# A change to a kernel

A Trainium2 kernel in Tile for eight cores. Each change is traced through the code before it is run; then its result is given, and at the end why.

## The inputs

From the reference program:

~~~python
kernel_name = 'mk_seq_preln_d1_jaxref_r8_9fd931'
~~~

The reference program's inputs, by name, type and shape, before any split over the cores:

~~~text
L0_attn_x: bfloat16 [16, 256, 128]
L0_attn_W_kv: bfloat16 [128, 32]
L0_attn_g_kv: bfloat16 [32]
L0_attn_W_kdec: bfloat16 [32, 128]
L0_attn_W_vdec: bfloat16 [32, 128]
L0_attn_W_q: bfloat16 [128, 64]
L0_attn_W_qdec: bfloat16 [64, 128]
L0_attn_W_krope: bfloat16 [128, 512]
L0_attn_W_qrope: bfloat16 [64, 512]
L0_attn_W_o: bfloat16 [128, 128]
L0_ffn_phi_w: bfloat16 [2048, 128]
L0_ffn_phi_b: bfloat16 [2048]
L0_ffn_expert_w: bfloat16 [64, 128, 128]
L0_ffn_expert_b: bfloat16 [64, 128]
~~~

## The kernel

This version passes the check below. Parts that the changes do not touch are left out, as marked.

~~~python
from contextlib import ExitStack
import numpy as np
import ml_dtypes
import concourse.bass as bass
from concourse import mybir
AF = mybir.ActivationFunctionType
ALU = mybir.AluOpType
AX = mybir.AxisListType
F32 = mybir.dt.float32
BF = mybir.dt.bfloat16
def input_shard_spec():
    return {}
def _rope_np():
    inv = 1.0 / 10000.0 ** (np.arange(0, 32, 2, dtype=np.float32) / 32)
    fr = np.outer(np.arange(256, dtype=np.float32), inv)
    emb = np.concatenate([fr, fr], -1)
    return np.cos(emb).astype(np.float32), np.sin(emb).astype(np.float32)
def slow_path(tc, nc, ins, outs):
    x2 = ins["L0_attn_x"].rearrange("b t d -> (b t) d")
    o2 = outs[0].rearrange("b t d -> (b t) d")
    cos, sin = _rope_np()
    mask = np.zeros((128, 2, 256), np.float32)
# ... lines 23 to 28 left out
    x1d = nc.dram_tensor("slow_x1", [4096, 128], F32)
    with tc.sbuf_pool(name="slow_c", bufs=1) as cp, tc.sbuf_pool(name="slow_w", bufs=1) as wp, \
            tc.psum_pool(name="slow_p", bufs=2) as pp:
        dma = nc.sync.dma_start
        ident = cp.tile([128, 128], BF, name="s_ident")
        dma(out=ident[:], in_=d_id[:])
        cs = cp.tile([32, 2, 256], F32, name="s_cs")
        dma(out=cs[:], in_=d_cs[:])
        mk = cp.tile([128, 2, 256], F32, name="s_mk")
        dma(out=mk[:], in_=d_mask[:])
        W = {}
        for k, shp in (("W_kv", [128, 32]), ("W_q", [128, 64]), ("W_kdec", [32, 128]), ("W_vdec", [32, 128]),
                       ("W_qdec", [64, 128]), ("W_krope", [128, 512]), ("W_qrope", [64, 512]), ("W_o", [128, 128])):
            W[k] = cp.tile(shp, BF, name="s_" + k)
            dma(out=W[k][:], in_=ins["L0_attn_" + k][:, :])
        g = cp.tile([128, 32], BF, name="s_g")
        dma(out=g[:], in_=ins["L0_attn_g_kv"][:].unsqueeze(0).to_broadcast([128, 32]))
        for k, rows in (("W_krope", 128), ("W_qrope", 64)):
            r = cp.tile([rows, 16, 2, 16], BF, name="s_rot" + k)
# ... lines 48 to 51 left out
        eps5 = cp.tile([128, 1], F32, name="s_eps5")
        nc.vector.memset(eps5[:], 1e-5)
        eps6 = cp.tile([128, 1], F32, name="s_eps6")
        nc.vector.memset(eps6[:], 1e-6)
        def rstd_of(var, eps, shape, tag):
            t = wp.tile(shape, F32, name="s_rs" + tag)
            nc.scalar.activation(out=t[:], in_=var, func=AF.Ln, bias=eps[:])
            nc.scalar.activation(out=t[:], in_=t[:], func=AF.Exp, scale=-0.5)
            return t
        def norm(src, dst, tag, clip=False):
            st = wp.tile([128, 6], F32, name="s_st" + tag)
            mv = wp.tile([128, 2], F32, name="s_mv" + tag)
            nc.vector.bn_stats(out=st[:], in_=src)
            nc.vector.bn_aggr(out=mv[:], in_=st[:])
            rs = rstd_of(mv[:, 1:2], eps5, [128, 1], tag)
            nc.vector.tensor_scalar(out=dst, in0=src, scalar1=mv[:, 0:1], scalar2=rs[:], op0=ALU.subtract, op1=ALU.mult)
        def tp(dst, src, rows=128, cols=128):
            ps = pp.tile([128, 128], BF, name="s_tp")
            nc.tensor.transpose(ps[:cols, :rows], src, ident[:rows, :rows])
            nc.vector.tensor_copy(out=dst, in_=ps[:cols, :rows])
        sc = 1.0 / np.sqrt(np.float32(40.0))
        with tc.For_i(0, 16, 1) as b:
            xs = wp.tile([128, 2, 128], BF, name="s_x")
            dma(out=xs[:], in_=x2[bass.ds(b * 256, 256), :].rearrange("(t p) d -> p t d", p=128))
            xn = wp.tile([128, 2, 128], BF, name="s_xn")
            xnT = wp.tile([128, 256], BF, name="s_xnT")
# ... lines 78 to 80 left out
            kvn = wp.tile([128, 2, 32], BF, name="s_kvn")
            kvT = wp.tile([32, 256], BF, name="s_kvT")
            vv = wp.tile([128, 2, 128], BF, name="s_v")
            for t in range(2):
                ps = pp.tile([128, 512], F32, name="s_mm")
                nc.tensor.matmul(ps[:, :32], lhsT=xnT[:, t * 128:(t + 1) * 128], rhs=W["W_kv"][:], start=True, stop=True)
                sq = wp.tile([128, 32], F32, name="s_sq")
                ss = wp.tile([128, 1], F32, name="s_ss")
                kc = wp.tile([128, 32], F32, name="s_kc")
# ... lines 90 to 96 left out
                ps2 = pp.tile([128, 512], F32, name="s_mm")
                nc.tensor.matmul(ps2[:, :128], lhsT=kvT[:, t * 128:(t + 1) * 128], rhs=W["W_vdec"][:], start=True, stop=True)
                nc.vector.tensor_copy(out=vv[:, t, :], in_=ps2[:, :128])
            qcT = wp.tile([64, 256], BF, name="s_qcT")
            ps = pp.tile([128, 512], F32, name="s_mm")
            nc.tensor.matmul(ps[:64, :256], lhsT=W["W_q"][:], rhs=xnT[:], start=True, stop=True)
            nc.vector.tensor_copy(out=qcT[:], in_=ps[:64, :256])
            ao = wp.tile([128, 2, 128], BF, name="s_ao")
            with tc.For_i(0, 16, 1) as h:
                hr = bass.ds(h * 32, 32)
                hc = bass.ds(h * 8, 8)
                rr = []
                for nm, src, wk, wc in (("q", qcT, "W_qrope", "W_qdec"), ("k", xnT, "W_krope", "W_kdec")):
                    ps = pp.tile([128, 512], F32, name="s_mm")
                    nc.tensor.matmul(ps[:32, :256], lhsT=W[wk][:, hr], rhs=src[:], start=True, stop=True)
                    nc.tensor.matmul(ps[:32, 256:], lhsT=W["rot" + wk][:].rearrange("p h a b -> p (h a b)")[:, hr], rhs=src[:], start=True, stop=True)
                    t1 = wp.tile([32, 256], F32, name="s_t1")
                    t2 = wp.tile([32, 256], F32, name="s_t2")
                    ro = wp.tile([32, 256], BF, name="s_ro" + nm)
# ... lines 116 to 118 left out
                    ps2 = pp.tile([128, 512], F32, name="s_mm")
                    nc.tensor.matmul(ps2[:8, :256], lhsT=W[wc][:, hc], rhs=(src if nm == "q" else kvT)[:], start=True, stop=True)
                    co = wp.tile([8, 256], BF, name="s_co" + nm)
                    nc.vector.tensor_copy(out=co[:], in_=ps2[:8, :256])
                    rr.append((ro, co))
                (qr, qc), (kr, kc) = rr
                P = wp.tile([128, 2, 256], BF, name="s_P")
                l = wp.tile([128, 2], F32, name="s_l")
                for qt in range(2):
                    qs = slice(qt * 128, qt * 128 + 128)
                    ps = pp.tile([128, 512], F32, name="s_mm")
                    nc.tensor.matmul(ps[:, :256], lhsT=qr[:, qs], rhs=kr[:], start=True, stop=False)
                    nc.tensor.matmul(ps[:, :256], lhsT=qc[:, qs], rhs=kc[:], start=False, stop=True)
                    sm = wp.tile([128, 256], F32, name="s_sm")
                    mx = wp.tile([128, 1], F32, name="s_mx")
                    nc.vector.tensor_tensor(out=sm[:], in0=ps[:, :256], in1=mk[:, qt, :], op=ALU.add)
                    nc.vector.tensor_reduce(out=mx[:], in_=sm[:], axis=AX.X, op=ALU.max)
                    nc.vector.tensor_scalar(out=mx[:], in0=mx[:], scalar1=-float(sc), scalar2=None, op0=ALU.mult)
                    nc.scalar.activation(out=P[:, qt, :], in_=sm[:], func=AF.Exp, bias=mx[:], scale=float(sc), accum_out=l[:, qt:qt + 1])
                nc.vector.reciprocal(out=l[:], in_=l[:])
                PT = wp.tile([128, 2, 256], BF, name="s_PT")
# ... lines 140 to 142 left out
                for qt in range(2):
                    ps = pp.tile([128, 512], F32, name="s_mm")
# ... lines 145 to 147 left out
            for t in range(2):
                aoT = wp.tile([128, 128], BF, name="s_aoT")
                tp(aoT[:], ao[:, t, :])
                ps = pp.tile([128, 512], F32, name="s_mm")
                nc.tensor.matmul(ps[:, :128], lhsT=aoT[:], rhs=W["W_o"][:], start=True, stop=True)
                x1 = wp.tile([128, 128], F32, name="s_x1")
                nc.vector.tensor_tensor(out=x1[:], in0=ps[:, :128], in1=xs[:, t, :], op=ALU.add)
                dma(out=x1d[bass.ds(b * 256 + t * 128, 128), :], in_=x1[:])
        phiT = cp.tile([128, 2048], BF, name="s_phiT")
        for j in range(16):
            ph = wp.tile([128, 128], BF, name="s_ph")
            dma(out=ph[:], in_=ins["L0_ffn_phi_w"][j * 128:(j + 1) * 128, :])
            tp(phiT[:, j * 128:(j + 1) * 128], ph[:])
        brow = cp.tile([1, 2048], BF, name="s_brow")
        dma(out=brow[:], in_=ins["L0_ffn_phi_b"][:].unsqueeze(0))
        ones = cp.tile([1, 128], BF, name="s_ones")
        nc.vector.memset(ones[:], 1.0)
        acc = cp.tile([128, 16, 128], F32, name="s_acc")
        nc.vector.memset(acc[:], 0.0)
        Yt = cp.tile([128, 16, 128], BF, name="s_Yt")
        def logits(i, by_slot):
            x1 = wp.tile([128, 128], F32, name="f_x1")
            dma(out=x1[:], in_=x1d[bass.ds(i * 128, 128), :])
            xn = wp.tile([128, 128], BF, name="f_xn")
            norm(x1[:], xn[:], "f")
            xT = wp.tile([128, 128], BF, name="f_xT")
            tp(xT[:], xn[:])
            L = wp.tile([128, 2048], F32, name="f_L")
            for c in range(4):
                ps = pp.tile([128, 512], F32, name="s_mm")
                nc.tensor.matmul(ps[:], lhsT=xT[:], rhs=phiT[:, c * 512:(c + 1) * 512], start=True, stop=False)
                nc.tensor.matmul(ps[:], lhsT=ones[:], rhs=brow[:, c * 512:(c + 1) * 512], start=False, stop=True)
                nc.vector.tensor_copy(out=L[:, c * 512:(c + 1) * 512], in_=ps[:])
            if by_slot:
                view = lambda t: t[:].rearrange("p (n s) -> p s n", n=64)
                G, N = 32, 64
            else:
                view = lambda t: t[:].rearrange("p (n s) -> p n s", n=64)
                G, N = 64, 32
            m = wp.tile([128, G], F32, name="f_m")
            nc.vector.tensor_reduce(out=m[:], in_=view(L), axis=AX.X, op=ALU.max)
            nc.vector.tensor_tensor(out=view(L), in0=view(L), in1=m[:].unsqueeze(2).to_broadcast([128, G, N]), op=ALU.subtract)
            nc.scalar.activation(out=L[:], in_=L[:], func=AF.Exp)
            nc.vector.tensor_reduce(out=m[:], in_=view(L), axis=AX.X, op=ALU.add)
            nc.vector.reciprocal(out=m[:], in_=m[:])
            D = wp.tile([128, 2048], BF, name="f_D")
            nc.vector.tensor_tensor(out=view(D), in0=view(L), in1=m[:].unsqueeze(2).to_broadcast([128, G, N]), op=ALU.mult)
            return x1, xn, D
        with tc.For_i(0, 32, 1) as i:
            _, xn, D = logits(i, False)
            for c in range(4):
                ps = pp.tile([128, 512], F32, name="s_mm")
                for k in range(4):
                    j = 4 * c + k
                    nc.tensor.matmul(ps[:, k * 128:(k + 1) * 128], lhsT=D[:, j * 128:(j + 1) * 128], rhs=xn[:], start=True, stop=True)
                a = acc[:, 4 * c:4 * c + 4, :].rearrange("p a b -> p (a b)")
                nc.vector.tensor_tensor(out=a, in0=a, in1=ps[:], op=ALU.add)
        with tc.For_i(0, 16, 1) as j:
            a = acc[:].rearrange("p j d -> p (j d)")[:, bass.ds(j * 128, 128)]
            nc.vector.tensor_scalar(out=a, in0=a, scalar1=-33000.0, scalar2=65000.0, op0=ALU.max, op1=ALU.min)
            z = wp.tile([128, 128], F32, name="m_z")
            norm(a, z[:], "m")
            zt = wp.tile([128, 128], BF, name="m_zt")
            nc.scalar.activation(out=zt[:], in_=z[:], func=AF.Tanh)
            zT = wp.tile([128, 128], BF, name="m_zT")
            tp(zT[:], zt[:])
            we = wp.tile([128, 4, 128], BF, name="m_we")
            dma(out=we[:], in_=ins["L0_ffn_expert_w"][bass.ds(j * 4, 4)].rearrange("n d h -> d n h"))
            bb = wp.tile([128, 128], BF, name="m_bb")
            for k in range(4):
                dma(out=bb[32 * k:32 * k + 32, :], in_=ins["L0_ffn_expert_b"][bass.ds(j * 4 + k, 1), :].to_broadcast([32, 128]))
            ps = pp.tile([128, 512], F32, name="s_mm")
            for k in range(4):
                nc.tensor.matmul(ps[32 * k:32 * k + 32, :128], lhsT=zT[:, 32 * k:32 * k + 32], rhs=we[:, k, :], start=True, stop=True, tile_position=(0, 32 * k))
            nc.vector.tensor_tensor(out=Yt[:].rearrange("p j d -> p (j d)")[:, bass.ds(j * 128, 128)], in0=ps[:, :128], in1=bb[:], op=ALU.add)
        with tc.For_i(0, 32, 1) as i:
            x1, _, C = logits(i, True)
            CT = wp.tile([128, 16, 128], BF, name="f_CT")
            for j in range(16):
                tp(CT[:, j, :], C[:, j * 128:(j + 1) * 128])
            ps = pp.tile([128, 512], F32, name="s_mm")
            for j in range(16):
                nc.tensor.matmul(ps[:, :128], lhsT=CT[:, j, :], rhs=Yt[:, j, :], start=j == 0, stop=j == 15)
            ob = wp.tile([128, 128], BF, name="f_o")
            nc.vector.tensor_tensor(out=ob[:], in0=ps[:, :128], in1=x1[:], op=ALU.add)
            dma(out=o2[bass.ds(i * 128, 128), :], in_=ob[:])
from concourse.libnrt import PhysicalAddress
from concourse.kernels.custom_comms.operand import get_peer_info
PE, ACT, DVE, POOL, SP = (mybir.EngineType.PE, mybir.EngineType.Activation, mybir.EngineType.DVE,
                          mybir.EngineType.Pool, mybir.EngineType.SP)
GROUPS = [list(range(8))]
HEAT = 3
LIM_LO, LIM_HI = float(2.0 ** -57), float(2.0 ** 57)
COMB = 0
ACT_R = ((1, 2), (1, 3))
POOL_D = ((0, 0), (1, 0), (1, 1))
def _consts():
    P = np.arange(128)
    cos, sin = _rope_np()
    ident = np.eye(128, dtype=np.float32)
    sel_c = (P[:, None] // 8 == P[None, :] // 8).astype(np.float32)
    ones = np.full((128, 128), 1.0 / 128, np.float32)
    sel_r = (P[:, None] // 8 == np.arange(16)[None, :]).astype(np.float32)
    one = np.ones((128, 32), np.float32)
    cent = (ident - ones).astype(np.float32)
    pack = np.concatenate([ident, cos.T[P % 32], sin.T[P % 32], cent, sel_c, ones, sel_r, one], 1)
    return pack.astype(ml_dtypes.bfloat16), None
def fast_path(tc, nc, ins, outs):
    x2 = ins["L0_attn_x"].rearrange("b t d -> (b t) d")
    o2 = outs[0].rearrange("b t d -> (b t) d")
    pack, _ = _consts()
    d_pack = nc.inline_tensor(pack, name="c_pack")
    SC = float(1.0 / np.sqrt(np.float32(40.0)))
    with ExitStack() as st:
        cp = st.enter_context(tc.sbuf_pool(name="cp", bufs=1))
        wp = st.enter_context(tc.sbuf_pool(name="wp", bufs=3))
        pa = st.enter_context(tc.psum_pool(name="pa", bufs=2))
        po = st.enter_context(tc.psum_pool(name="po", bufs=1))
        pb = st.enter_context(tc.psum_pool(name="pb", bufs=1))
        pr = st.enter_context(tc.psum_pool(name="pr", bufs=2))
        def A():
            return pa.tile([128, 2, 512], F32, name="A")
        def R(dt=F32):
            return pr.tile([128, 512 if dt == F32 else 1024], dt, name="R")
        def B(dt=F32):
            return pb.tile([128, 512 if dt == F32 else 1024], dt, name="B")
        def O():
            return po.tile([128, 512], F32, name="O")
        pid = nc.sync.partition_id()
        nc.scalar.preload_act_table_set("natural_log_exp_and_others")
        xa = cp.tile([128, 2, 2, 128], BF, name="xa")
        nc.sync.dma_start(out=xa[:], in_=x2[bass.ds(pid * 512, 512), :].rearrange("(b p t) d -> p b t d", b=2, t=2))
        ct = cp.tile([128, pack.shape[1]], BF, name="ct")
        nc.scalar.dma_start(out=ct[:, 0:640], in_=d_pack[:, 0:640])
        ident = ct[:, 0:128]
        cst = ct[:, 128:640].rearrange("p (a t) -> p a t", a=2)
        cent, selC, onesm, selR, one = ct[:, 640:768], ct[:, 768:896], ct[:, 896:1024], ct[:, 1024:1040], ct[:, 1040:1072]
        W = {}
        def loadw(k, shp, eng):
            W[k] = cp.tile(shp, BF, name="w_" + k)
            eng.dma_start(out=W[k][:], in_=ins["L0_attn_" + k][:, :])
        loadw("W_krope", [128, 512], nc.gpsimd)
        W["W_qrope"] = cp.tile([128, 512], BF, name="w_qrope")
        nc.gpsimd.memset(W["W_qrope"][64:128, :], 0.0)
        nc.scalar.dma_start(out=W["W_qrope"][0:64, :], in_=ins["L0_attn_W_qrope"][:, :])
        W["W_q"] = cp.tile([128, 128], BF, name="w_q")
# ... lines 294 to 298 left out
        gcol = cp.tile([32, 1], BF, name="gcol")
# ... lines 300 to 302 left out
        phin = cp.tile([128, 16, 128], BF, name="phin")
        nc.sync.dma_start(out=phin[:], in_=ins["L0_ffn_phi_w"].rearrange("(p s) d -> p s d", s=16))
        bnat = cp.tile([128, 16], BF, name="bnat")
        nc.sync.dma_start(out=bnat[:], in_=ins["L0_ffn_phi_b"].rearrange("(p s) -> p s", s=16))
        ph2 = cp.tile([128, 16, 128], BF, name="ph2")
        loadw("W_o", [128, 128], nc.sync)
        we = cp.tile([128, 8, 128], BF, name="we")
        nc.sync.dma_start(out=we[:], in_=ins["L0_ffn_expert_w"][bass.ds(pid * 8, 8)].rearrange("n d h -> d n h"))
        be = cp.tile([1, 1024], BF, name="be")
        nc.sync.dma_start(out=be[:], in_=ins["L0_ffn_expert_b"].rearrange("n h -> (n h)")[bass.ds(pid * 1024, 1024)].unsqueeze(0))
        warm = cp.tile([128, 512], BF, name="warm")
        nc.vector.memset(warm[:], 0.0)
        hb = [None]
        def heat(n, dep=None):
            for _ in range(n):
                r = warm[:] if dep is None else dep
                nc.tensor.matmul(hb[0][:, 0:r.shape[-1]], lhsT=warm[0:r.shape[0], 0:128], rhs=r, start=True, stop=True)
        eps5 = cp.tile([128, 1], F32, name="eps5")
        nc.vector.memset(eps5[:], 1e-5)
        one1 = cp.tile([128, 1], F32, name="one1")
        nc.vector.memset(one1[:], 1.0)
        keep = cp.tile([128, 1], F32, name="keep")
        put = cp.tile([128, 1], F32, name="put")
# ... lines 326 to 328 left out
        zero = cp.tile([1, 512], BF, name="zero")
        nc.vector.memset(zero[:], 0.0)
        eps6 = cp.tile([128, 1], F32, name="eps6")
        nc.vector.memset(eps6[:], 1e-6)
        oa = [cp.tile([128, 7, 256 + 2 * b], BF, name="oa%d" % b) for b in range(2)]
        ob = [cp.tile([128, 256 + 2 * b], BF, name="ob%d" % b) for b in range(2)]
# ... lines 335 to 337 left out
        kpad = cp.tile([32, 4, 4, 4, 8], BF, name="kpad")
        nc.vector.memset(kpad[:], 0.0)
        rall = cp.tile([128, 1344], BF, name="rall")
        def rstd_of(out, var, eps, scale=1.0):
            nc.scalar.activation(out=out, in_=var, func=AF.Ln, bias=eps, scale=scale)
            nc.scalar.activation(out=out, in_=out, func=AF.Exp, scale=-0.5)
        def stats(n, src, tag):
            mv = wp.tile([128, n, 2], F32, name="mv" + tag)
            s6 = [wp.tile([128, 6], F32, name="s6" + tag, bufs=4) for t in range(n)]
            for t in range(n):
                nc.vector.bn_stats(out=s6[t][:], in_=src(t))
            for t in range(n):
                nc.vector.bn_aggr(out=mv[:, t, :], in_=s6[t][:])
            rs = wp.tile([128, n], F32, name="rs" + tag)
            rstd_of(rs[:], mv[:, :, 1], eps5[:])
            return rs, mv
        def normalise(n, src, dst, rs, mv):
            for t in range(n):
                nc.vector.tensor_scalar(out=dst(t), in0=src(t), scalar1=mv[:, t, 0:1], scalar2=rs[:, t:t + 1],
                                        op0=ALU.subtract, op1=ALU.mult)
        x1 = cp.tile([128, 2, 2, 128], F32, name="x1")
        xn2 = cp.tile([128, 2, 2, 128], BF, name="xn2")
        xn2T = cp.tile([128, 2, 256], BF, name="xn2T")
        xn = cp.tile([128, 4, 128], BF, name="xn")
        xnT = cp.tile([128, 512], BF, name="xnT")
        qcT = cp.tile([128, 512], BF, name="qcT")
        kvT = cp.tile([32, 512], BF, name="kvT")
        va = [cp.tile([128, 2, 16, 9], BF, name="va%d" % b) for b in range(2)]
        kcm = [cp.tile([128, 4, 256], BF, name="kcm%d" % b) for b in range(2)]
        qc = [cp.tile([128, 256], BF, name="qc%d" % b) for b in range(2)]
        phiT = cp.tile([128, 16, 16, 8], BF, name="phiT")
        phf = phiT[:].rearrange("d q p r -> d (q p r)")
        Dh = [[cp.tile([128, 1024], BF, name="D%d%d" % (h, i)) for i in range(4)] for h in range(2)]
        CT = cp.tile([128, 16, 512], BF, name="CT")
        rcv = [cp.tile([128, 8, 128], BF, name="rcv%d" % h) for h in range(2)]
        snd = [cp.tile([128, 8, 128], BF, name="snd%d" % h) for h in range(2)]
        qd = cp.tile([128, 4, 4, 8], BF, name="permq")
        nc.gpsimd.memset(qd[64:128], 0.0)
        qdf = qd[:].rearrange("p j v c -> p (j v c)")
        gf = cp.tile([32, 1], F32, name="gf")
        def rot(k, rows, eng):
            r = cp.tile([rows, 16, 2, 16], BF, name="rot" + k)
            v = W[k][:].rearrange("p (h a b) -> p h a b", h=16, a=2)
            eng.tensor_scalar(out=r[:, :, 0, :], in0=v[:, :, 1, :], scalar1=-1.0, scalar2=None, op0=ALU.mult)
            eng.tensor_copy(out=r[:, :, 1, :], in_=v[:, :, 0, :])
            W["r" + k] = r[:].rearrange("p h a b -> p (h a b)")
        def phi_sub(c, eng):
            s4 = slice(4 * c, 4 * c + 4)
            eng.tensor_tensor(out=ph2[:, s4], in0=phin[:, s4], in1=phin[:, s4, 0:1].to_broadcast([128, 4, 128]), op=ALU.subtract)
            eng.tensor_copy(out=ph2[:, s4, 0], in_=bnat[:, s4])
        def phi_tp(c):
            tps = B(BF)
            for k in range(4):
                nc.tensor.transpose(tps[:, k * 128:(k + 1) * 128], ph2[:, 4 * c + k, :], ident)
            o = phiT[:, :, 4 * c:4 * c + 4, :].rearrange("d q p r -> d p r q")
            i_ = tps[:, 0:512].rearrange("d (p r q) -> d p r q", p=4, r=8)
            (nc.vector.tensor_copy if c % 2 else nc.scalar.copy)(out=o, in_=i_)
        rope_t, pend = {}, []
        def flush():
            while pend:
                eng, d, tm = pend.pop()
                eng.tensor_tensor(out=d[:], in0=tm[:, 0, :], in1=tm[:, 1, :], op=ALU.add)
        def half(n, late=False):
            b, v, isq = n // 8, (n % 8) // 2, n % 2
            src, wk = (qcT, "W_qrope") if isq else (xnT, "W_krope")
            ps = R()[:].rearrange("p (a t) -> p a t", a=2)
            r = src[:, b * 256:b * 256 + 256]
            nc.tensor.matmul(ps[:, 0, :], lhsT=W[wk][:, v * 128:(v + 1) * 128], rhs=r, start=True, stop=True)
            nc.tensor.matmul(ps[:, 1, :], lhsT=W["r" + wk][:, v * 128:(v + 1) * 128], rhs=r, start=True, stop=True)
            tm = wp.tile([128, 2, 256], BF, name="ropet", bufs=4)
            def rest():
                nc.vector.tensor_tensor(out=tm[:], in0=ps, in1=cst, op=ALU.mult)
                flush()
                d = cp.tile([128, 256], BF, name="rope%d" % n)
                rope_t[n] = d
                if not isq and n > 6:
                    nc.gpsimd.tensor_tensor(out=d[:], in0=tm[:, 0, :], in1=tm[:, 1, :], op=ALU.add)
                else:
                    pend.append((nc.vector, d, tm))
            if late:
                return rest
            rest()
        kpf = kpad[:].rearrange("p u j v c -> p u (j v c)")
        def content_k(b, c):
            ps = B()
            for v in range(2):
                nc.tensor.matmul(ps[:, v * 256:v * 256 + 256], lhsT=kpf[:, 2 * c + v, :], rhs=kvT[:, b * 256:b * 256 + 256], start=True, stop=True)
            nc.scalar.copy(out=kcm[b][:, 2 * c:2 * c + 2].rearrange("p v t -> p (v t)"), in_=ps[:])
        def content_qv(b):
            ps = B()
            nc.tensor.matmul(ps[:, 0:256], lhsT=qdf, rhs=qcT[:, b * 256:b * 256 + 256], start=True, stop=True)
            for t in range(2):
                nc.tensor.matmul(ps[:, 256 + t * 128:384 + t * 128], lhsT=kvT[:, b * 256 + t * 128:b * 256 + t * 128 + 128], rhs=W["W_vdec"][:], start=True, stop=True)
            nc.scalar.copy(out=qc[b][:], in_=ps[:, 0:256])
            nc.scalar.copy(out=va[b][:, :, :, 0:8], in_=ps[:, 256:512].rearrange("p (t h c) -> p t h c", t=2, h=16))
        pts, o4s = {}, {}
        def scores(v):
            b, u = v // 4, v % 4
            kr, qr = rope_t[2 * v], rope_t[2 * v + 1]
            tls = [A(), A()]
            for _ in range(HEAT if v else 0):
                nc.tensor.matmul(tls[0][:, 0, 0:256], lhsT=warm[:, 0:128], rhs=warm[:, 0:256], start=True, stop=True)
            for ks, qs, os_ in ((slice(0, 128), slice(0, 256), slice(0, 256)), (slice(128, 256), slice(128, 256), slice(256, 384))):
                for part, src_k, src_q in ((0, kr, qr), (1, kcm[b][:, u], qc[b])):
                    for j in range(4):
                        rr = slice(32 * j, 32 * j + 32)
                        nc.tensor.matmul(tls[j // 2][:, j % 2, os_], lhsT=src_k[rr, ks], rhs=src_q[rr, qs], start=part == 0,
                                         stop=part == 1, tile_position=(32 * j, 0))
            pts[v] = []
            for i in range(2):
                pt = wp.tile([128, 2, 384], BF, name="pt", bufs=4)
                nc.scalar.activation(out=pt[:], in_=tls[i][:, :, 0:384], func=AF.Exp, scale=SC)
                dg = pt[:].rearrange("p h (x q) -> p h x q", x=3)[:, :, 0::2, :]
                nc.gpsimd.affine_select(out=dg, in_=dg, pattern=[[0, 2], [0, 2], [1, 128]], compare_op=ALU.is_ge,
                                        fill=0.0, base=0, channel_multiplier=-1)
                pts[v].append(pt)
        def values(v):
            b, u = v // 4, v % 4
            if u == 0:
                o4s[b] = O()[:, 0:288].rearrange("p (t h c) -> p t h c", t=2, h=16)
            o4, pp_ = o4s[b], pts.pop(v)
            for j in range(4):
                h = 4 * u + j
                q = pp_[j // 2][:, j % 2, :]
                nc.tensor.matmul(o4[:, 1, h, :], lhsT=q[:, 128:256], rhs=va[b][:, 0, h, :], start=True, stop=False)
                nc.tensor.matmul(o4[:, 1, h, :], lhsT=q[:, 256:384], rhs=va[b][:, 1, h, :], start=False, stop=True)
                nc.tensor.matmul(o4[:, 0, h, :], lhsT=q[:, 0:128], rhs=va[b][:, 0, h, :], start=True, stop=True)
        def chain2(b):
            o4 = o4s[b]
            rl = wp.tile([128, 2, 16], F32, name="rl")
            nc.vector.reciprocal(out=rl[:], in_=o4[:, :, :, 8])
            ao = wp.tile([128, 2, 16, 8], BF, name="ao")
            nc.vector.tensor_tensor(out=ao[:], in0=o4[:, :, :, 0:8], in1=rl[:].unsqueeze(3).to_broadcast([128, 2, 16, 8]), op=ALU.mult)
            yield
            nc.gpsimd.tensor_copy(out=rall[:, 32 * b:32 * b + 32], in_=rl[:].rearrange("p t h -> p (t h)"))
            tps = (B if b else R)(BF)
            for t in range(2):
                nc.tensor.transpose(tps[:, t * 128:(t + 1) * 128], ao[:, t].rearrange("p h c -> p (h c)"), ident)
            yield
            aoT = wp.tile([128, 256], BF, name="aoT")
            nc.vector.tensor_copy(out=aoT[:], in_=tps[:, 0:256])
            yield
            wps = (B if b else R)()
            av = aoT[:].rearrange("p (k t) -> p t k", t=2)
            for t in range(2):
                nc.tensor.matmul(wps[:, t * 128:(t + 1) * 128], lhsT=av[:, t, :], rhs=W["W_o"][:], start=True, stop=True)
            yield
            nc.vector.tensor_tensor(out=x1[:, b], in0=wps[:, 0:256].rearrange("p (t d) -> p t d", t=2), in1=xa[:, b], op=ALU.add)
            yield
            rs, mv = stats(2, lambda t: x1[:, b, t, :], "2")
            yield
            normalise(2, lambda t: x1[:, b, t, :], lambda t: xn2[:, b, t, :], rs, mv)
            yield
            tps = (B if b else R)(BF)
            for t in range(2):
                nc.tensor.transpose(tps[:, t * 128:(t + 1) * 128], xn2[:, b, t, :], ident)
            yield
            nc.vector.tensor_scalar(out=xn2T[:, b, :], in0=tps[:, 0:256], scalar1=keep[:], scalar2=put[:], op0=ALU.mult, op1=ALU.add)
        Es, sms = {}, {}
        def logits(h, i):
            ps = A()
            lhsT = xn2T[:, i // 2, (i % 2) * 128:(i % 2) * 128 + 128]
            for k in range(2):
                o = (2 * h + k) * 512
                nc.tensor.matmul(ps[:, k, :], lhsT=lhsT, rhs=phf[:, o:o + 512], start=True, stop=True)
            sms[h, i] = ps
        def expo(h, i):
            E = wp.tile([128, 1024], BF, name="E", bufs=5)
            nc.scalar.activation(out=E[:], in_=sms[h, i][:].rearrange("p a c -> p (a c)"), func=AF.Exp)
            Es[h, i] = E
        def fold(h, i):
            e3 = Es[h, i][:].rearrange("p (e a r) -> p e a r", e=4, r=8)
            s1 = wp.tile([128, 4, 16, 8], BF, name="s1")
            nc.vector.tensor_tensor(out=s1[:], in0=e3[:, :, 0:16, :], in1=e3[:, :, 16:32, :], op=ALU.add)
            sms[h, i] = s1
        def sums(h, i):
            s1 = sms[h, i]
            sm = O()
            for a in range(16):
                nc.tensor.matmul(sm[:, 0:32], lhsT=ident, rhs=s1[:, :, a, :], start=a == 0, stop=a == 15)
            sms[h, i] = sm
        def recip(h, i):
            rb, sm = rall[:, 64 + 128 * h + 32 * i:96 + 128 * h + 32 * i], sms.pop((h, i))
            if (h, i) in ACT_R:
                ln = wp.tile([128, 32], F32, name="lnd")[:]
                nc.scalar.activation(out=ln, in_=sm[:, 0:32], func=AF.Ln)
                nc.scalar.activation(out=rb, in_=ln, func=AF.Exp, scale=-1.0)
                return
            with nc.allow_low_precision(reason="the reciprocals multiply bf16 exps"):
                nc.vector.reciprocal(out=rb, in_=sm[:, 0:32])
        def scale(h, i):
            e3 = Es.pop((h, i))[:].rearrange("p (e a r) -> p e a r", e=4, r=8)
            rb = rall[:, 64 + 128 * h + 32 * i:96 + 128 * h + 32 * i].rearrange("p (e r) -> p e r", e=4)
            (nc.gpsimd if (h, i) in POOL_D else nc.vector).tensor_tensor(out=Dh[h][i][:].rearrange("p (e a r) -> p e a r", e=4, r=8), in0=e3,
                                    in1=rb.unsqueeze(2).to_broadcast([128, 4, 32, 8]), op=ALU.mult)
        xps_, xcnt = {}, {}
        def xtilde(h, i):
            if h not in xps_:
                xps_[h], xcnt[h] = [B()[:], A()[:, 0]] if h else [R()[:], R()[:]], 0
            xcnt[h] += 1
            for q in range(8):
                nc.tensor.matmul(xps_[h][q // 4][:, (q % 4) * 128:(q % 4) * 128 + 128], lhsT=Dh[h][i][:, q * 128:q * 128 + 128],
                                 rhs=xn2[:, i // 2, i % 2, :], start=xcnt[h] == 1 and q % 4 == 0, stop=xcnt[h] == 4, skip_group_check=True)
        def evict(h):
            nc.scalar.copy(out=snd[h][:, 0:4].rearrange("p q d -> p (q d)"), in_=xps_[h][0][:, :])
            nc.vector.tensor_copy(out=snd[h][:, 4:8].rearrange("p q d -> p (q d)"), in_=xps_[h][1][:, :])
        def combine(b, g):
            cols = slice(b * 256, b * 256 + 256)
            ps = A()
            for k in range(4):
                nc.tensor.matmul(ps[:, k // 2, (k % 2) * 256:(k % 2) * 256 + 256],
                                 lhsT=phiT[:, 4 * g + k].rearrange("d p r -> d (p r)"), rhs=xn2T[:, b, :], start=True, stop=True)
            def exps(*halves):
                for a in halves or (0, 1):
                    nc.scalar.activation(out=CT[:, 4 * g + 2 * a:4 * g + 2 * a + 2, cols], in_=ps[:, a].rearrange("p (k t) -> p k t", k=2), func=AF.Exp)
            return exps
        sps_ = {}
        def combine_sum(b, lo, hi):
            if lo == 0:
                sps_[b] = R()
            for q in range(lo, hi):
                nc.tensor.matmul(sps_[b][:, (q % 2) * 256:(q % 2) * 256 + 256], lhsT=selC, rhs=CT[:, q, b * 256:b * 256 + 256],
                                 start=q == 0, stop=q >= 14, skip_group_check=True)
        def combine_rec(b):
            ln = wp.tile([128, 512], F32, name="lnc")[:]
            nc.scalar.activation(out=ln, in_=sps_[b][:], func=AF.Ln)
            yield
            nc.scalar.activation(out=rall[:, 320 + 512 * b:832 + 512 * b], in_=ln, func=AF.Exp, scale=-1.0)
        def combine_mul(b, *es):
            cols = slice(b * 256, b * 256 + 256)
            rc = rall[:, 320 + 512 * b:832 + 512 * b].rearrange("p (a t) -> p a t", a=2)
            for e in es:
                v = CT[:, 4 * e:4 * e + 4, cols].rearrange("p (e a) t -> p e a t", a=2)
                (nc.gpsimd if b and e == 3 else nc.vector).tensor_tensor(out=v, in0=v, in1=rc.unsqueeze(1).to_broadcast([128, 2, 2, 256]), op=ALU.mult)
        order = st.enter_context(ExitStack())
        order.enter_context(tc.manual_schedule(engines={PE, ACT, DVE, POOL}))
        hb[0] = B()
        heat(10)
        for b in range(2):
            nc.gpsimd.memset(va[b][:, :, :, 8:9], 1.0)
# ... lines 578 to 581 left out
        nc.gpsimd.tensor_copy(out=qd[0:64], in_=W["W_qdec"][:].rearrange("p (v j c) -> p j v c", v=4, j=4))
        phi_sub(0, nc.gpsimd)
        phi_sub(1, nc.gpsimd)
        st1 = [stats(2, lambda t: xa[:, b, t, :], "1%d" % b) for b in range(2)]
        normalise(2, lambda t: xa[:, 0, t, :], lambda t: xn[:, t, :], *st1[0])
        rot("W_krope", 128, nc.vector)
        def transposed(b):
            tps = R(BF)
            for t in range(2):
                nc.tensor.transpose(tps[:, t * 128:(t + 1) * 128], xn[:, 2 * b + t, :], ident)
            nc.scalar.copy(out=xnT[:, b * 256:b * 256 + 256].rearrange("d (p t) -> d t p", t=2),
                           in_=tps[:, 0:256].rearrange("d (t p) -> d t p", t=2))
        lat = {}
        def latents(b):
            lat[b] = ps = O()
            nc.tensor.matmul(ps[:, 0:256], lhsT=W["W_q"][:], rhs=xnT[:, b * 256:b * 256 + 256], start=True, stop=True)
            for t in range(2):
                nc.tensor.matmul(ps[:, 256 + 32 * t:288 + 32 * t], lhsT=xnT[:, b * 256 + t * 128:b * 256 + t * 128 + 128], rhs=W["W_kv"][:], start=True, stop=True)
            junk = cp.tile([128, 2, 32], F32, name="junk%d" % b)
            nc.scalar.activation(out=junk[:].rearrange("p a c -> p (a c)"), in_=ps[:, 256:320], func=AF.Square)
            nc.scalar.copy(out=qcT[:, b * 256:b * 256 + 256], in_=ps[:, 0:256])
            ss = cp.tile([128, 2], F32, name="ss%d" % b)
            nc.vector.tensor_reduce(out=ss[:], in_=junk[:], axis=AX.X, op=ALU.add)
            lat[b] = ps, ss
        def kv_norm(b):
            ps, ss = lat[b]
            rs = cp.tile([128, 2], F32, name="rskv%d" % b)
            rstd_of(rs[:], ss[:], eps6[:], 1.0 / 32)
            kvn = cp.tile([128, 2, 32], BF, name="kvn%d" % b)
            nc.vector.tensor_tensor(out=kvn[:], in0=ps[:, 256:320].rearrange("p (t c) -> p t c", t=2),
                                    in1=rs[:].unsqueeze(2).to_broadcast([128, 2, 32]), op=ALU.mult)
            tp2 = po.tile([128, 1024], BF, name="O")
            for t in range(2):
                nc.tensor.transpose(tp2[:32, t * 128:(t + 1) * 128], kvn[:, t, :], ident)
            if b:
                nc.vector.tensor_scalar(out=kvT[:, 256:512], in0=tp2[:32, 0:256], scalar1=gf[:], scalar2=None, op0=ALU.mult)
            else:
                nc.scalar.activation(out=kvT[:, 0:256], in_=tp2[:32, 0:256], func=AF.Copy, scale=gf[:])
        transposed(0)
        heat(1)
        latents(0)
        half(0)
        heat(1)
        cq = A()
        nc.tensor.matmul(cq[:, 0, 0:256], lhsT=qdf, rhs=qcT[:, 0:256], start=True, stop=True)
        h1 = half(1, True)
        heat(1)
        nc.scalar.copy(out=qc[0][:], in_=cq[:, 0, 0:256])
        kv_norm(0)
        h1()
        flush()
        heat(1)
        half(2)
        ck = B()
        for v in range(2):
            nc.tensor.matmul(ck[:, v * 256:v * 256 + 256], lhsT=kpf[:, v, :], rhs=kvT[:, 0:256], start=True, stop=True)
        nc.scalar.copy(out=kcm[0][:, 0], in_=ck[:, 0:256])
        for t in range(2):
            nc.tensor.matmul(cq[:, 1, t * 128:t * 128 + 128], lhsT=kvT[:, t * 128:t * 128 + 128], rhs=W["W_vdec"][:], start=True, stop=True)
        nc.scalar.copy(out=va[0][:, :, :, 0:8], in_=cq[:, 1, 0:256].rearrange("p (t h c) -> p t h c", t=2, h=16))
        nc.scalar.copy(out=kcm[0][:, 1], in_=ck[:, 256:512])
        h3 = half(3, True)
        scores(0)
        h3()
        flush()
        normalise(2, lambda t: xa[:, 1, t, :], lambda t: xn[:, 2 + t, :], *st1[1])
        hb[0] = B()
        heat(2)
        transposed(1)
        scores(1)
        latents(1)
        kv_norm(1)
        content_k(0, 1)
        units = [(0, 0), (0, 1), (1, 0), (1, 1), (0, 2), (0, 3), (1, 2), (1, 3)]
        ch = iter(())
        def step(n):
            for _ in range(n):
                next(ch, None)
        for v in range(9):
            if v < 6:
                half(2 * v + 4)
                half(2 * v + 5)
            if v == 5:
                flush()
            if v == 6:
                step(1)
            if v == 7:
                step(9)
            if v < 2:
                content_k(1, v)
            if v == 2:
                content_qv(1)
            if v in (1, 2):
                phi_sub(v + 1, nc.vector)
            if 3 <= v < 7:
                phi_tp(v - 3)
            if v == 6:
                hb[0] = R()
                heat(2)
            if v == 7:
                hb[0] = B()
                heat(2)
            if v:
                values(v - 1)
            if v == 8:
                logits(*units[1])
            if 0 < v < 7:
                scores(v + 1)
            if v == 4:
                ch = chain2(0)
            step({4: 1, 5: 4, 6: 2}.get(v, 0))
            if v == 7:
                logits(*units[0])
                expo(*units[0])
        order.close()
        with tc.collective(replica_groups=GROUPS, shared_outs=[r[:] for r in rcv], sems=2, stream="x") as cc:
            incs = []
            def send(h):
                incs.append(cc.remote_dma_broadcast_einops(rcv[h][:].rearrange("p q d -> p (q d)"), snd[h][:].rearrange("p q d -> p (q d)"),
                                                           remote_sem=cc.sems[h], rearrange="R (p S) f -> S (p R) f"))
            order.enter_context(tc.manual_schedule(engines={PE, ACT, DVE}))
            ch, U = chain2(1), units
            expo(*U[1])
            step(1)
            fold(*U[0])
            step(1)
            logits(*U[2])
            expo(*U[2])
            step(1)
            fold(*U[1])
            step(1)
            sums(*U[0])
            logits(*U[3])
            step(2)
            expo(*U[3])
            recip(*U[0])
            scale(*U[0])
            sums(*U[1])
            fold(*U[2])
            c0 = combine(0, 0)
            c0()
            step(1)
            recip(*U[1])
            step(1)
            sums(*U[2])
            step(1)
            logits(*U[4])
            expo(*U[4])
            recip(*U[2])
            scale(*U[2])
            fold(*U[3])
            scale(*U[1])
            logits(*U[5])
            expo(*U[5])
            sums(*U[3])
            recip(*U[3])
            scale(*U[3])
            xtilde(*U[0])
            fold(*U[4])
# ... lines 741 to 744 left out
            recip(*U[4])
            scale(*U[4])
            logits(*U[7])
            expo(*U[7])
# ... lines 749 to 755 left out
            fold(*U[7])
            scale(*U[5])
            xtilde(*U[4])
            scale(*U[6])
            sums(*U[7])
            recip(*U[7])
            scale(*U[7])
            xtilde(*U[5])
            evict(0)
# ... lines 765 to 785 left out
        xc = cp.tile([128, 256], BF, name="xc")
        nc.vector.tensor_scalar(out=xc[:], in0=xps[:, 0:256], scalar1=-33000.0, scalar2=65000.0, op0=ALU.max, op1=ALU.min)
        rec0 = combine_rec(0)
        next(rec0)
        c11 = combine(1, 1)
        mps = O()
        nc.tensor.matmul(mps[:, 0:256], lhsT=cent, rhs=xc[:], start=True, stop=True)
        xq = cp.tile([128, 256], BF, name="xq")
        nc.scalar.activation(out=xq[:], in_=mps[:, 0:256], func=AF.Square)
        c11(0)
        hb[0] = R()
        heat(1)
        xm = cp.tile([128, 256], F32, name="xm")
        vps = B()
        nc.tensor.matmul(vps[:, 0:256], lhsT=onesm, rhs=xq[:], start=True, stop=True)
        rz = cp.tile([128, 256], F32, name="rz")
        rstd_of(rz[:], vps[:, 0:256], eps5[:])
        next(rec0, None)
        c2 = combine(1, 2)
        nc.vector.tensor_tensor(out=xm[:], in0=mps[:, 0:256], in1=rz[:], op=ALU.mult)
        zt = cp.tile([128, 256], BF, name="zt")
        nc.scalar.activation(out=rz[:], in_=xm[:], func=AF.Exp, scale=-2.0)
        nc.scalar.activation(out=rz[:], in_=rz[:], func=AF.Ln, bias=one1[:])
        nc.scalar.activation(out=rz[:], in_=rz[:], func=AF.Exp, scale=-1.0)
        c11(1)
        c2(0)
# ... lines 812 to 814 left out
        def clip(lo, hi):
            cl = wp.tile([128, 512], BF, name="cl")[:, 0:hi - lo]
            nc.vector.tensor_scalar(out=cl, in0=rall[:, lo:hi], scalar1=LIM_LO, scalar2=LIM_HI, op0=ALU.max, op1=ALU.min)
            nc.vector.tensor_tensor(out=cl, in0=rall[:, lo:hi], in1=cl, op=ALU.is_equal)
            chk.append(cl)
        def count(cnt, k):
            nc.tensor.matmul(cnt[0:1, 0:chk[k].shape[-1]], lhsT=one[:, 0:1], rhs=chk[k], start=k == 0, stop=k == 2, skip_group_check=True)
        combine_sum(1, 0, 6)
        yps = [O(), B()]
        for k in range(2):
            nc.tensor.matmul(yps[k][:32, :], lhsT=one[0:1, :], rhs=be[:, k * 512:(k + 1) * 512], start=True, stop=False, skip_group_check=True)
        heat(2)
        for e in range(8):
            nc.tensor.matmul(yps[e // 4][:32, (e % 4) * 128:(e % 4) * 128 + 128], lhsT=zt[:, 32 * e:32 * e + 32], rhs=we[:, e, :], start=False, stop=True, skip_group_check=True)
        yv = cp.tile([32, 2, 512], BF, name="yv")
# ... lines 830 to 838 left out
        for _ in combine_rec(1):
# ... lines 840 to 843 left out
        ya = cp.tile([128, 2, 1024], BF, name="ya")
# ... lines 845 to 850 left out
        with tc.collective(replica_groups=GROUPS, shared_outs=[o[:] for o in oa], sems=2, stream="o") as cc:
            for b in range(2):
                pt2 = [R()[:, 0:128], A()[:, 0, 0:128]] if b else [B()[:, 0:128], O()[:, 0:128]]
                for t in range(2):
                    if b and t:
# ... lines 856 to 859 left out
                    if b and t:
                        ctot = cp.tile([1, 1], F32, name="ctot")
# ... lines 862 to 865 left out
            for arm in tc.SwitchCoreId([POOL], n=128):
# ... lines 867 to 871 left out
                if rank:
                    info = get_peer_info(arm.pa, chip[0])
                    for b in range(2):
                        cc.remote_dma(oa[b][:, rank - 1], ob[b][:], remote_sem=cc.sems[b], pid=info.peer_pid,
                                      routing_id=info.peer_routing_id, dma_engine_mask=info.peer_dma_mask)
                else:
                    cc.wait_entry_barrier(synchronizes=[o[:] for o in oa])
                    tot = sum(bin(get_peer_info(chip[r], chip[0]).peer_dma_mask).count("1") for r in range(1, 8))
# ... lines 880 to 885 left out
        fs = cp.tile([1, 1], F32, name="fs")
        nc.vector.tensor_reduce(out=fs[:], in_=oa[1][0:1, :, 256], axis=AX.X, op=ALU.add)
        fi = cp.tile([1, 1], mybir.dt.int32, name="fi")
        nc.vector.tensor_tensor(out=fi[:], in0=fs[:], in1=ob[1][0:1, 256:257], op=ALU.add)
        return nc.values_load(fi[:], min_val=0, max_val=1024)
def kernel(tc, ins, outs):
    nc = tc.nc
    bad = fast_path(tc, nc, ins, outs)
    with tc.If(bad != 0):
        slow_path(tc, nc, ins, outs)
~~~

## The check

Each version is built for the chip and then run in the instruction-level simulator with its race detector on. The run must end, and the outputs must be finite and agree with the reference within bounds. A version can fail by a data race, a semaphore race, a deadlock, NaN or inf, wrong values, a read of memory that it has not written, or a refusal by the build. The simulator fills memory that was never written with NaN and refuses most reads of bytes that still belong to an earlier tile. Tile gives a tile its slot at its first write; tiles of one tag take their slots in the order in which the code first writes them, while other ready work may be reordered; a deadlock over slots is found when the kernel is built.

## Change 1, to the kernel above

~~~diff
--- before.py
+++ after.py
@@ -236,7 +236,6 @@
 PE, ACT, DVE, POOL, SP = (mybir.EngineType.PE, mybir.EngineType.Activation, mybir.EngineType.DVE,
                           mybir.EngineType.Pool, mybir.EngineType.SP)
 GROUPS = [list(range(8))]
-HEAT = 3
 LIM_LO, LIM_HI = float(2.0 ** -57), float(2.0 ** 57)
 COMB = 0
 ACT_R = ((1, 2), (1, 3))
@@ -434,23 +433,24 @@
         def scores(v):
             b, u = v // 4, v % 4
             kr, qr = rope_t[2 * v], rope_t[2 * v + 1]
-            tls = [A(), A()]
-            for _ in range(HEAT if v else 0):
-                nc.tensor.matmul(tls[0][:, 0, 0:256], lhsT=warm[:, 0:128], rhs=warm[:, 0:256], start=True, stop=True)
-            for ks, qs, os_ in ((slice(0, 128), slice(0, 256), slice(0, 256)), (slice(128, 256), slice(128, 256), slice(256, 384))):
-                for part, src_k, src_q in ((0, kr, qr), (1, kcm[b][:, u], qc[b])):
-                    for j in range(4):
-                        rr = slice(32 * j, 32 * j + 32)
-                        nc.tensor.matmul(tls[j // 2][:, j % 2, os_], lhsT=src_k[rr, ks], rhs=src_q[rr, qs], start=part == 0,
-                                         stop=part == 1, tile_position=(32 * j, 0))
             pts[v] = []
             for i in range(2):
-                pt = wp.tile([128, 2, 384], BF, name="pt", bufs=4)
-                nc.scalar.activation(out=pt[:], in_=tls[i][:, :, 0:384], func=AF.Exp, scale=SC)
+                tl = A()
+                for _ in range(0 if v == 0 else 2 if v < 4 else 1):
+                    nc.tensor.matmul(tl[:, 0, 0:256], lhsT=warm[:, 0:128], rhs=warm[:, 0:256], start=True, stop=True)
+                for ks, qs, os_ in ((slice(0, 128), slice(0, 256), slice(0, 256)), (slice(128, 256), slice(128, 256), slice(256, 384))):
+                    for part, src_k, src_q in ((0, kr, qr), (1, kcm[b][:, u], qc[b])):
+                        for j in (2 * i, 2 * i + 1):
+                            rr = slice(32 * j, 32 * j + 32)
+                            nc.tensor.matmul(tl[:, j % 2, os_], lhsT=src_k[rr, ks], rhs=src_q[rr, qs], start=part == 0,
+                                             stop=part == 1, tile_position=(32 * j, 0))
+                pt = wp.tile([128, 2, 384], BF, name="pt", bufs=6)
+                nc.scalar.activation(out=pt[:], in_=tl[:, :, 0:384], func=AF.Exp, scale=SC)
                 dg = pt[:].rearrange("p h (x q) -> p h x q", x=3)[:, :, 0::2, :]
                 nc.gpsimd.affine_select(out=dg, in_=dg, pattern=[[0, 2], [0, 2], [1, 128]], compare_op=ALU.is_ge,
                                         fill=0.0, base=0, channel_multiplier=-1)
                 pts[v].append(pt)
+                yield
         def values(v):
             b, u = v // 4, v % 4
             if u == 0:
@@ -641,38 +641,50 @@
         nc.scalar.copy(out=va[0][:, :, :, 0:8], in_=cq[:, 1, 0:256].rearrange("p (t h c) -> p t h c", t=2, h=16))
         nc.scalar.copy(out=kcm[0][:, 1], in_=ck[:, 256:512])
         h3 = half(3, True)
-        scores(0)
+        sc = scores(0)
+        next(sc)
+        next(sc)
         h3()
+        hb[0] = B()
+        heat(1)
+        half(4)
+        sc = scores(1)
+        next(sc)
+        half(5)
         flush()
+        content_k(0, 1)
+        next(sc)
         normalise(2, lambda t: xa[:, 1, t, :], lambda t: xn[:, 2 + t, :], *st1[1])
-        hb[0] = B()
-        heat(2)
-        transposed(1)
-        scores(1)
-        latents(1)
-        kv_norm(1)
-        content_k(0, 1)
         units = [(0, 0), (0, 1), (1, 0), (1, 1), (0, 2), (0, 3), (1, 2), (1, 3)]
         ch = iter(())
         def step(n):
             for _ in range(n):
                 next(ch, None)
-        for v in range(9):
+        for v in range(1, 9):
+            if v < 7:
+                sc = scores(v + 1)
+                next(sc)
+            if v == 1:
+                transposed(1)
             if v < 6:
                 half(2 * v + 4)
+            if v == 1:
+                latents(1)
+            if v < 6:
                 half(2 * v + 5)
-            if v == 5:
                 flush()
+            if v in (1, 2):
+                phi_sub(v + 1, nc.vector)
+            if v == 2:
+                content_qv(1)
             if v == 6:
                 step(1)
+            if v < 7:
+                next(sc)
+            if v == 1:
+                kv_norm(1)
             if v == 7:
                 step(9)
-            if v < 2:
-                content_k(1, v)
-            if v == 2:
-                content_qv(1)
-            if v in (1, 2):
-                phi_sub(v + 1, nc.vector)
             if 3 <= v < 7:
                 phi_tp(v - 3)
             if v == 6:
@@ -681,12 +693,11 @@
             if v == 7:
                 hb[0] = B()
                 heat(2)
-            if v:
-                values(v - 1)
+            values(v - 1)
+            if v in (1, 2):
+                content_k(1, v - 1)
             if v == 8:
                 logits(*units[1])
-            if 0 < v < 7:
-                scores(v + 1)
             if v == 4:
                 ch = chain2(0)
             step({4: 1, 5: 4, 6: 2}.get(v, 0))
~~~

### Trace

1. The diff, hunk by hunk.
 - `HEAT = 3` goes. Its only printed use is in `scores`; lines left out cannot be seen.
 - `scores` becomes a generator. There is one `A` tile per half (j = 2i, 2i+1), warm matmuls per tile, tag `pt` from 4 to 6 buffers, and a `yield` after each half.
 - Prologue: `scores(0)` is driven by two `next`. `half(4)`, `half(5)`, `scores(1)` and `content_k(0, 1)` come forward; `transposed(1)`, `latents(1)` and `kv_norm(1)` go into the loop.
 - Loop: `range(1, 9)`. `scores(v + 1)` is split around the halves and `flush()` runs on every trip. `content_k(1, ·)` comes after `values`, and `content_qv(1)` and `phi_sub` move.

2. Is each generator advanced far enough? Each has two yields, and `pts[v].append(pt)` precedes each. Prologue: 0 twice, 1 twice. Loop v=1..6: `scores(v + 1)` once at the top and once at `if v < 7: next(sc)`, which makes 2..7. At v=7 and v=8 none is made. So `pts[0..7]` hold two tiles each before `values` pops them. A third `next`, which would end the generator, is never called.

3. Does `rope_t[2v]`, `rope_t[2v+1]` exist and hold data at the first `next`?
 - scores(0): `half(0)`, then `h1()` flushes rope 0 and pends 1, and `flush()` writes 1. Good.
 - scores(1): `half(2)` pends 2; `h3()` flushes 2 and pends 3; `half(4)` calls `flush()` inside `rest`, writing 3 and pending 4. Only then is `scores(1)` advanced, so the explicit flush that used to follow `h3()` is replaced by the one inside `half(4)`.
 - scores(2), at v=1: `half(5)` wrote rope 4, the following `flush()` wrote 5.
 - v=1 issues halves 6 and 7, then `flush()`; scores(3) at v=2 reads them. Middle trip v=3: scores(4) reads rope 8 (the `nc.gpsimd` add at v=2) and 9 (flushed at v=2). Last, v=6: scores(7) reads 14 and 15, made at v=5. Every read follows its write in program order.

4. The other score operands. scores(0) and scores(1) read `kcm[0][:, 0]` and `[:, 1]`, both copied before `h3`, and `qc[0]`. scores(2) and scores(3) read `kcm[0][:, 2:4]`, from `content_k(0, 1)` in the prologue. scores(4) at v=3 reads `kcm[1][:, 0]` from `content_k(1, 0)` at v=1, and `qc[1]` from `content_qv(1)` at v=2. scores(6) at v=5 reads `kcm[1][:, 2]` from `content_k(1, 1)` at v=2. All are written earlier.

5. Batch 1 inputs, now later. `normalise(..., st1[1])` fills `xn[:, 2:4]` in the prologue. At v=1 `transposed(1)` writes `xnT[:, 256:512]`, `latents(1)` writes `qcT[:, 256:512]`, and `kv_norm(1)` writes `kvT[:, 256:512]`. Halves 4 to 7 have n//8 = 0 and need only batch 0. `half(8)` and `half(9)` come at v=2. `content_k(1, 0)` comes after `kv_norm(1)` in the same trip, and `content_qv(1)` a trip later. `values(4)`, the first to read `va[1]`, is at v=5.

6. Could tag `pt` with six slots jam? At v=1 the tiles of scores 0, 1 and 2 are all written before `values(0)` releases two: exactly six. At v=2 the first tile of scores(3) takes a slot that `values(0)` freed on the previous trip. At v=6 the live tiles are of scores 5, 6 and 7, with 0..4 popped by then. Four slots would have closed a cycle; six are enough, and each slot's last reader precedes its next writer.

7. Tag `A`, two slots of two banks. `cq` takes one; its last read is the `va[0]` copy, before scores(0). The tiles go (0,0), (0,1), (1,0) and so on. Each is read by its own `activation` before the yield, so a third tile waits only on an Exp already issued. Nothing between the two `next` calls takes an `A`; `logits` takes one at v=7 and one at v=8. No cycle arises.

8. Tag `O`, one slot. `lat[1]` is written at v=1 by `latents(1)`. Its readers are `junk`, the `qcT` copy and `kvn`, all before `tp2`. `tp2` is read by the `kvT` write in `kv_norm(1)`, and then `values(0)` takes `o4s[0]` later in the same trip. Had `kv_norm(1)` come after `values(0)`, its `tp2` would have waited on `o4s[0]`, which lives until v=4; it does not. At v=4 `chain2(0)`'s first step reads `o4s[0]`, and at v=5 `values(4)` takes the slot.

9. Tag `B`, one slot. `ck` is fully copied before `hb[0] = B()` and `heat(1)`. `content_k(0, 1)` then takes the slot, and no printed `heat` uses the stale `hb[0]` before `hb[0] = R()` at v=6. `content_qv(1)`, `content_k(1, ·)` and `phi_tp` each read out what they write at once.
 Tag `R`, two slots. The tile of `half(3, True)` is read by `h3()` with no other `R` between. `chain2(0)`'s tiles: step 2 at v=5, read at step 3; step 4, read at step 5; step 8 at the end of v=6, read by `step(9)` at v=7. Halves end at v=5, before the chain's steps of that trip.

10. Is there a row-tile conflict in PSUM? The Trainium skill's PSUM page says two TensorE writes from different row tiles of one tiling mode into one bank × quadrant collide. In `tl[:, j % 2, os_]` with j = 2i or 2i+1, each bank takes one j only, so one row tile per bank, as before. The warm matmul into bank 0 has `warm[:, 0:128]` on all 128 rows. It shares the rows of the j matmul that follows, and the same page has matmuls start and complete in program order. The next owner of a bank with another row tile comes only after the ACT read that releases the slot.

11. Accumulation. Per bank the order is warm (start and stop), 0:256 start, 0:256 stop, 256:384 start, 256:384 stop. A start clears bits, not data, over the bank, and the 0:256 group is closed before the second group begins. The Exp reads columns 0:384 of both banks, all written, and the warm zeros are overwritten by the `start=True` matmul.

12. Other moved work. `phi_sub(2)` at v=1 and `phi_sub(3)` at v=2 precede `phi_tp(2)` at v=5 and `phi_tp(3)` at v=6. Tag `ropet` has four slots, and one tile at most is pending across a half. `chain2(0)` makes 1 + 4 + 1 + 2 steps, then `step(9)` finishes `xn2T[:, 0]` before `logits(0, 0)`. Space grows by 2 × 1536 bytes per partition; the printed tiles add up to roughly 150 KiB of the 208, so the growth is small.

13. Can the in-order queues block one another? PE, ACT, DVE and POOL follow program order, and steps 3 to 9 found every wait aimed at an earlier instruction: Pool's `affine_select` waits on an Exp already issued, and `half(8)`'s Pool add comes after its own multiply. No cycle.

14. Weighing. No fault was found. The riskiest new access is the third pair of `pt` tiles written ahead of `values(v - 1)`, closed by `bufs=6`; next is `tp2` in the single `O` slot, closed by `kv_norm(1)` standing before `values(v - 1)`. The remaining doubt is in unseen lines, such as another use of `HEAT`. The forecast is a pass.

Verdict before the run: it passes the check (chance of passing: 90 in 100).

### Result

The version passed the check.

## Why change 1 passed

A near version read memory that it had not written, or went out of bounds:

~~~text
concourse.bass_interp.WorkerFailure: Worker process crashed during simulation: 1 (exit code 1), 2 (exit code 1), 3 (exit code 1), 4 (exit code 1), 5 (exit code 1), 6 (exit code 1), 7 (exit code 1), 8 (exit code 1)
Worker 1 raised RuntimeError: Attempt to read data for sbuf tensor rope7_440 (id: 102) accessed memory that's uninitialized
(The other workers' errors are in this exception's `raised`, and on stderr.)
~~~

From that version to this one:

~~~diff
--- before.py
+++ after.py
@@ -237,5 +237,4 @@
                           mybir.EngineType.Pool, mybir.EngineType.SP)
 GROUPS = [list(range(8))]
-HEAT = 1
 LIM_LO, LIM_HI = float(2.0 ** -57), float(2.0 ** 57)
 COMB = 0
@@ -438,5 +437,5 @@
             for i in range(2):
                 tl = A()
-                for _ in range(HEAT if v else 0):
+                for _ in range(0 if v == 0 else 2 if v < 4 else 1):
                     nc.tensor.matmul(tl[:, 0, 0:256], lhsT=warm[:, 0:128], rhs=warm[:, 0:256], start=True, stop=True)
                 for ks, qs, os_ in ((slice(0, 128), slice(0, 256), slice(0, 256)), (slice(128, 256), slice(128, 256), slice(256, 384))):
@@ -647,16 +646,14 @@
         next(sc)
         h3()
-        flush()
-        normalise(2, lambda t: xa[:, 1, t, :], lambda t: xn[:, 2 + t, :], *st1[1])
+        hb[0] = B()
+        heat(1)
+        half(4)
         sc = scores(1)
         next(sc)
-        half(4)
-        transposed(1)
-        latents(1)
         half(5)
         flush()
+        content_k(0, 1)
         next(sc)
-        kv_norm(1)
-        content_k(0, 1)
+        normalise(2, lambda t: xa[:, 1, t, :], lambda t: xn[:, 2 + t, :], *st1[1])
         units = [(0, 0), (0, 1), (1, 0), (1, 1), (0, 2), (0, 3), (1, 2), (1, 3)]
         ch = iter(())
@@ -668,8 +665,12 @@
                 sc = scores(v + 1)
                 next(sc)
+            if v == 1:
+                transposed(1)
             if v < 6:
                 half(2 * v + 4)
+            if v == 1:
+                latents(1)
+            if v < 6:
                 half(2 * v + 5)
-            if v == 5:
                 flush()
             if v in (1, 2):
@@ -681,4 +682,6 @@
             if v < 7:
                 next(sc)
+            if v == 1:
+                kv_norm(1)
             if v == 7:
                 step(9)
~~~

The place most easily broken is the rope add that `half` leaves in `pend`. For an odd n, such as 7, `rest()` writes the product `tm`, flushes the add pended before it, and for its own add only appends `(nc.vector, d, tm)`. `rope7` gets its bytes only when a later `flush()` runs.

In the new loop `scores(v + 1)` starts at the top of the trip, before any half. At v=2, `next(sc)` therefore reads `rope_t[6]` and `rope_t[7]`, made at v=1. The `flush()` after `half(2 * v + 5)`, now on every trip with v < 6, writes `rope7` at v=1.

In the near version that flush stood under `if v == 5:`. At v=1 `half(7)` pended its add, and scores(3) was issued at v=2 ahead of `half(8)`, whose own `flush()` would have written it. The message names exactly that tensor: `rope7_440` "accessed memory that's uninitialized".

The loop before the change also had its explicit `flush()` only at v=5, but there `scores(v + 1)` stood at the end of the trip and read halves made a trip earlier. Rope 5, for scores(2), was flushed by `half(6)` first.

The rule, from the code and the message: a deferred write must be issued before the read.

On a chip. No chip run of this version is shown, and a pass in the simulator leaves that open.

The trace in hindsight. The forecast was right. Step 3 decided it: "v=1 issues halves 6 and 7, then `flush()`; scores(3) at v=2 reads them", which is the very read that failed in the near version. Step 14 ranked the `pt` tiles and `tp2` as riskier and did not name this access.

Step 1 is false in "`flush()` runs on every trip": it stands under `if v < 6`, so trips 6 to 8 have none, and none is needed there because no half is made after v=5. Step 11 is false in "Per bank the order is warm": the warm matmuls write `tl[:, 0, 0:256]` only, so bank 1 has none, and scores(0) has none at all. Its conclusion on columns 0:384 stands.

Step 12's "roughly 150 KiB" recounts for the printed tiles of `fast_path`, and so do the 2 × 1536 bytes; tiles in left-out lines come on top. The pass settles the space doubt, and the doubt about another executed use of `HEAT`.

To carry over. When a consumer moves to the top of a software-pipelined loop and its producer defers the last write to a pending list, check for each trip that a flush is issued between the producer and that read.
